# A change to a kernel

A Trainium2 kernel in raw Bass. Each change is traced through the code before it is run; then its result is given, and at the end why.

## The inputs

From the reference program:

~~~python
kernel_name = 'mk_adaln_d2_jaxref_r4_15f364'
~~~

The reference program's inputs, by name, type and shape:

~~~text
L0_attn_x: float32 [2, 1024, 512]
L0_attn_Wk: float32 [64, 512]
L0_attn_Wv: float32 [64, 512]
L0_attn_Wq: float32 [64, 512]
L0_attn_Wa_w: float32 [64, 512]
L0_attn_Wa_b: float32 [64]
L0_attn_lam: float32 [64]
L0_attn_norm_w: float32 [64]
L0_attn_Wo: float32 [512, 64]
L0_ffn_w_gate_up: float32 [4096, 512]
L0_ffn_w_proj: float32 [512, 2048]
L0_c: float32 [2, 512]
L0_wmod: float32 [512, 3072]
L1_attn_time_decay: float32 [512]
L1_attn_time_first: float32 [512]
L1_attn_time_mix_key: float32 [1, 1, 512]
L1_attn_time_mix_value: float32 [1, 1, 512]
L1_attn_time_mix_receptance: float32 [1, 1, 512]
L1_attn_Wk: float32 [512, 512]
L1_attn_Wv: float32 [512, 512]
L1_attn_Wr: float32 [512, 512]
L1_attn_Wo: float32 [512, 512]
L1_ffn_wq_gate: int32 [1408, 512]
L1_ffn_s_gate: float32 [1408]
L1_ffn_wq_up: int32 [1408, 512]
L1_ffn_s_up: float32 [1408]
L1_ffn_wq_down: int32 [512, 1408]
L1_ffn_s_down: float32 [512]
L1_c: float32 [2, 512]
L1_wmod: float32 [512, 3072]
~~~

## The kernel

This version passes the check below. Parts that the changes do not touch are left out, as marked.

~~~python
from contextlib import ExitStack
import concourse.bass as bass
from concourse import mybir
F32 = mybir.dt.float32
BF16 = mybir.dt.bfloat16
F16 = mybir.dt.float16
I32 = mybir.dt.int32
ALU = mybir.AluOpType
ACT = mybir.ActivationFunctionType
AX = mybir.AxisListType
P = 128
B, S, D = 2, 1024, 512
KD = D // P
NS = 64
TG = 512
NJ = TG // P
NG = B * S // TG
GB = S // TG
NT = B * S // P
NC = S // P
H0 = 2048
H1 = 1408
M0, M1 = H0 // P, H1 // P
GROUP = 64
MID = P // 2 - 1
REFINE = 5
SETTLED = 4e-12
SPAN = 2.3e17
HS = 16.0
NSCALE = 64.0
EPS_LN, EPS_RMS0, EPS_F32 = 1e-5, 1e-6, 1.1920928955078125e-07
SURPRISE = 1.0 + 1e-6
NEG_INF = -1e38
class Count:
    def __init__(self, eng, sem, start=0):
        self.eng, self.sem, self.start, self.n = eng, sem, start, 0
    def did(self, ins):
        ins.then_inc(self.sem, 1)
        self.n += 1
    def settle(self):
        self.eng.wait_ge(self.sem, self.start + self.n)
    def link(self, ins):
        self.did(ins)
        self.settle()
# ... lines 45 to 50 stand in the diff
    body(steps - 1, False)
def prepare(nc, dram, keep, ctx):
    MS = 4
    def sb(name, shape, dt):
        return ctx.enter_context(nc.sbuf_tensor(name, shape, dt))
    def pb(name, shape, dt=F32):
        return ctx.enter_context(nc.psum_tensor(name, shape, dt))
    def sem(name):
        return ctx.enter_context(nc.semaphore(name))
    ident, ones, cum, half, mask = keep["ident"], keep["ones"], keep["cum"], keep["half"], keep["mask"]
    groupmean = keep["groupmean"]
    cT = sb("cT", [P, 2, KD, B], F32)
    csilu = sb("csilu", [P, 2, KD, B], F32)
    ctmp = sb("ctmp", [P, 2, KD, B], F32)
    cbc = sb("cbc", [P, 2, KD, B, P], F32)
    wmod = sb("wmod", [P, MS, KD, D], F32)
    gmag = sb("gmag", [P, D], F32)
    gsgn = sb("gsgn", [P, D], F32)
    sdown = sb("sdown", [P, D], F32)
    lam = sb("lam", [P, NS], F32)
    sgu = sb("sgu", [P, 2, M1], F32)
    decay = sb("decay", [P, KD], F32)
# ... lines 73 to 79 stand in the diff
    lam_exp, lam_sig, lam_ln = sem("lam_exp"), sem("lam_sig"), sem("lam_ln")
    dve_steps, decay_exp = sem("dve_steps"), sem("decay_exp")
    sections = [(la, j) for la in range(2) for j in range(6)]
    KIND = {0: 0, 1: 1, 3: 2, 4: 3}
    block = ctx.enter_context(nc.Block())
    @block.sync
    def _(sp):
        for la in range(2):
            sp.dma_start(cT[:, la], dram[f"c{la}"].rearrange("(k p) b -> p k b", p=P)).then_inc(c_in, 16)
        for n, (la, j) in enumerate(sections):
            if n >= MS:
                sp.wait_ge(mod_ps, (n - MS) + 1 + sum(jj in (2, 5) for _, jj in sections[:n - MS + 1]))
            sp.dma_start(wmod[:, n % MS], dram[f"wmod{la}"][:, j * D:(j + 1) * D]
                         .rearrange("(k p) n -> p k n", p=P)).then_inc(wmod_in[n % MS], 16)
        sp.dma_start(keep["w4"][:], dram["w4"].rearrange("(k p) n -> p k n", p=P)).then_inc(kept_in, 16)
        sp.dma_start(keep["wo0"][:], dram["wo0"]).then_inc(kept_in, 16)
        sp.wait_ge(kept_in, 32)
    @block.gpsimd
    def _(pool):
        params = [(lam[:], dram["lam"].partition_broadcast(P)), (keep["bab"][:], dram["wab"].partition_broadcast(P)),
                  (sdown[:], dram["sdown"].partition_broadcast(P)),
                  (keep["normw"][:], dram["normw"].rearrange("(p a) -> p a", a=1)),
                  (sgu[:, 0], dram["sgate"]),
                  (sgu[:, 1], dram["sup"]),
                  (decay[:], dram["decay"]),
                  (keep["first"][:], dram["first"]),
                  (keep["mix"][:], dram["mix"])]
        for dst, src in params:
            pool.dma_start(dst, src).then_inc(params_in, 16)
        nc.gpsimd.memset(ident[:], 0.0).then_inc(consts, 1)
        nc.gpsimd.memset(ones[:], 1.0).then_inc(consts, 1)
        nc.gpsimd.memset(groupmean[:], 1.0 / GROUP).then_inc(consts, 1)
        nc.gpsimd.memset(mask[:], 0.5).then_inc(consts, 1)
        pool.wait_ge(consts, 4)
        nc.gpsimd.affine_select(out=ident[:], in_=ident[:], compare_op=ALU.not_equal, fill=1.0, base=0,
                                pattern=[[-1, P]], channel_multiplier=1).then_inc(consts, 1)
        nc.gpsimd.affine_select(out=half[:, 0:1], in_=ones[:, 0:1], compare_op=ALU.is_ge, fill=0.0, base=MID,
                                pattern=[[0, 1]], channel_multiplier=-1).then_inc(consts, 1)
        nc.gpsimd.affine_select(out=half[:, 1:2], in_=ones[:, 0:1], compare_op=ALU.is_gt, fill=0.0, base=-MID,
                                pattern=[[0, 1]], channel_multiplier=1).then_inc(consts, 1)
        nc.gpsimd.affine_select(out=cum[:], in_=ones[:], compare_op=ALU.is_ge, fill=0.0, base=0,
                                pattern=[[1, P]], channel_multiplier=-1).then_inc(consts, 1)
        nc.gpsimd.affine_select(out=mask[:, 0:2], in_=mask[:, 0:2], compare_op=ALU.is_gt, fill=0.0, base=0,
                                pattern=[[0, 2], [1, P]], channel_multiplier=-1).then_inc(consts, 1)
        nc.gpsimd.affine_select(out=mask[:, 2], in_=mask[:, 2], compare_op=ALU.is_ge, fill=0.0, base=0,
                                pattern=[[1, P]], channel_multiplier=-1).then_inc(consts, 1)
        nc.gpsimd.affine_select(out=groupmean[:, 0:GROUP], in_=groupmean[:, 0:GROUP], compare_op=ALU.is_gt,
                                fill=0.0, base=GROUP, pattern=[[0, GROUP]], channel_multiplier=-1).then_inc(gmean_ready, 1)
        nc.gpsimd.affine_select(out=groupmean[:, GROUP:P], in_=groupmean[:, GROUP:P], compare_op=ALU.is_ge,
                                fill=0.0, base=-GROUP, pattern=[[0, GROUP]], channel_multiplier=1).then_inc(gmean_ready, 1)
    @block.scalar
    def _(act):
        act.wait_ge(c_in, 32)
        nc.scalar.activation(ctmp[:], cT[:], ACT.Tanh, scale=0.5).then_inc(c_tanh, 1)
        act.wait_ge(params_in, 16 * 9)
        nc.scalar.activation(lam[:], lam[:], ACT.Exp, scale=-1.0).then_inc(lam_exp, 1)
# ... lines 136 to 141 stand in the diff
        n_out = 0
        for n, (la, j) in enumerate(sections):
            pe.wait_ge(wmod_in[n % MS], 16 * (n // MS + 1))
            for b in ([None] if j in KIND else range(B)):
                if n_out >= 2:
                    pe.wait_ge(mod_out, n_out - 1)
                dst = ps[n_out % 2]
                if b is None:
                    for f in range(KD):
                        for k in range(KD):
                            mm = nc.tensor.matmul(dst[:, f * B:(f + 1) * B], wmod[:, n % MS, k, f * P:(f + 1) * P],
                                                  csilu[:, la, k, :], start=(k == 0), stop=(k == KD - 1))
                else:
                    for k in range(KD):
                        mm = nc.tensor.matmul(dst[:], cbc[:, la, k, b, :], wmod[:, n % MS, k, :],
                                              start=(k == 0), stop=(k == KD - 1))
                mm.then_inc(mod_ps, 1)
                n_out += 1
        pe.wait_ge(gmean_ready, 2)
    @block.vector
    def _(dve):
        c = Count(dve, dve_steps)
        dve.wait_ge(c_tanh, 1)
        dve.wait_ge(c_in, 32)
        c.link(nc.vector.scalar_tensor_tensor(ctmp[:], ctmp[:], 1.0, cT[:], ALU.add, ALU.mult))
        nc.vector.tensor_scalar(csilu[:], ctmp[:], 0.5, None, ALU.mult).then_inc(c_silu, 1)
        dve.wait_ge(c_silu, 1)
        nc.vector.tensor_copy(cbc[:].rearrange("p l k b n -> p (l k b) n"),
                              csilu[:].rearrange("p l k (b o) -> p (l k b) o", o=1).broadcast_to([P, 2 * KD * B, P])
                              ).then_inc(c_silu, 1)
        dve.wait_ge(lam_exp, 1)
        c.link(nc.vector.tensor_scalar(lam[:], lam[:], 1.0, None, ALU.add))
        nc.vector.reciprocal(lam[:], lam[:]).then_inc(lam_sig, 1)
        dve.wait_ge(lam_sig, 1)
        nc.vector.tensor_scalar(lam[:], lam[:], 1e-8, None, ALU.add).then_inc(lam_sig, 2)
        dve.wait_ge(lam_ln, 1)
        nc.vector.tensor_scalar(keep["loga4"][:], lam[:], 4.0, None, ALU.mult).then_inc(dve_steps, 1)
        c.n += 1
        dve.wait_ge(decay_exp, 1)
        c.did(nc.vector.tensor_scalar(keep["wdecay"][:], decay[:], -1.0, None, ALU.mult))
# ... lines 182 to 205 left out
                    else:
                        last = nc.vector.tensor_scalar(gate, gate, {(0, 2): 1.0, (0, 5): 1.0 / NSCALE, (1, 2): 0.5}[la, j],
                                                       None, ALU.mult)
                    last.then_inc(mod_out, 1)
                n_out += 1
def scan_inputs(nc, dram, keep, scan, ctx):
    def sb(name, shape, dt=F32):
        return ctx.enter_context(nc.sbuf_tensor(name, shape, dt))
    def pb(name, shape, dt=F32):
        return ctx.enter_context(nc.psum_tensor(name, shape, dt))
    def sem(name):
        return ctx.enter_context(nc.semaphore(name))
    x = sb("ln_x", [P, NJ, D])
    taken = sb("ln_taken", [P, 1])
    stats, mv = sb("ln_stats", [P, NJ, 6]), sb("ln_mv", [P, NJ, 2])
    rstd, nmr = sb("ln_rstd", [P, NJ]), sb("ln_nmr", [P, NJ])
    xn = x
    hT = sb("ln_hT", [P, KD, TG])
    sq = sb("kq_sq", [P, NJ, 2, NS])
    norm, inorm, var = sb("kq_norm", [P, NJ, 2]), sb("kq_inorm", [P, NJ, 2]), sb("ln_var", [P, NJ])
    power = sb("power_in", [P, 2 * NJ])
    z, la = sb("gate_z", [P, NJ, NS]), sb("log_alpha", [P, NJ, NS])
    up, upin, down = (sb(n, [P, NJ, NS]) for n in ("up", "upin", "down"))
    lprev, be = upin, z
    kt, qy = sq, sb("qy_tilde", [P, NJ, NS])
    bt = sb("b_tilde", [P, NJ, NS])
    btT = sb("bT", [NS, NJ, P])
    eh = scan["eh"]
    pt = [pb(f"in_t{i}", [P, TG]) for i in range(2)]
    pp = pb("in_proj", [P, NJ, 4 * NS])
    pc = pb("in_cum", [P, TG])[:, 0:NJ * NS].rearrange("p (j d) -> p j d", d=NS)
    pe_sum = pb("in_sum", [P, TG])[0:NS, 0:2 * NJ].rearrange("p (j k) -> p j k", k=2)
    pl = [pb(f"in_l{i}", [P, TG]) for i in range(2)]
    x_in, ln_steps, xn_ready = sem("x_in"), sem("ln_steps"), sem("xn_ready")
    t_full, h_ready, proj = sem("t_full"), sem("h_ready"), sem("proj")
    sq_ready, z_ready, tanh_z, la_ready, cum_ready = (
        sem("sq_ready"), sem("z_ready"), sem("tanh_z"), sem("la_ready"), sem("cum_ready"))
    alpha_ready, lp_ready, exps_ready, tilde_ready = (
        sem("alpha_ready"), sem("lp_ready"), sem("exps_ready"), sem("tilde_ready"))
    kt_full, kt_out, l_full, l_out = sem("kt_full"), sem("kt_out"), sem("l_full"), sem("l_out")
    v_out, bt_kept = sem("v_out"), sem("bt_kept")
    var_ready, rstd_ready, norm_ready, inorm_ready, power_ready = (
        sem("var_ready"), sem("rstd_ready"), sem("norm_ready"), sem("inorm_ready"), sem("power_ready"))
# ... lines 249 to 255 stand in the diff
    def _(sp):
        def load_x(g):
# ... lines 258 to 275 stand in the diff
            nc.vector.memset(taken[:], 0.0)
            for j in range(NJ):
# ... lines 278 to 293 stand in the diff
                                        codes[:, i * CUT:(i + 1) * CUT], 128.0, None, ALU.subtract).then_inc(codes_out, 1)
            dve.wait_ge(proj, g + 1 + 1)
# ... lines 296 to 310 stand in the diff
                                              inorm[:, :, j:j + 1].broadcast_to([P, NJ, NS]), ALU.mult))
            dve.wait_ge(tanh_z, g + 1)
            nc.vector.scalar_tensor_tensor(la[:], z[:], 1.0, keep["loga4"][:].unsqueeze(1).broadcast_to([P, NJ, NS]),
                                           ALU.add, ALU.mult).then_inc(la_ready, 1)
            convert(1)
            dve.wait_ge(la_ready, g + 1)
            dve.wait_ge(cum_ready, g + 1)
            nc.vector.tensor_tensor(lprev[:], pc, la[:], ALU.subtract).then_inc(lp_ready, 1)
            dve.wait_ge(alpha_ready, g + 1)
            c.link(nc.vector.tensor_scalar(be[:], scan["al"][:, bass.ds(g * NJ, NJ)], -1.0, 1.0, ALU.mult, ALU.add))
            dve.wait_ge(exps_ready, g + 2)
            c.link(nc.vector.tensor_tensor(be[:], be[:], down[:], ALU.mult))
            for j in range(2):
                nc.vector.tensor_tensor(kt[:, :, j], scan["kq"][:, bass.ds(g * NJ, NJ), j], upin[:],
                                        ALU.mult).then_inc(tilde_ready, 1)
            nc.vector.tensor_tensor(qy[:], scan["kq"][:, bass.ds(g * NJ, NJ), 1], up[:], ALU.mult).then_inc(tilde_ready, 1)
            dve.wait_ge(bt_kept, g + 1)
            nc.vector.tensor_tensor(bt[:], scan["kq"][:, bass.ds(g * NJ, NJ), 0], be[:],
# ... lines 329 to 343 stand in the diff
        pool.wait_ge(power_ready, 1)
# ... lines 345 to 358 stand in the diff
        def modulated(g):
            b = g // GB
            for k in range(KD):
                act.wait_ge(t_full, g * KD + k + 1 + 1)
                if k == 0:
                    act.wait_ge(proj, g + 1)
# ... lines 365 to 371 stand in the diff
            act.wait_ge(z_ready, g + 1)
# ... lines 373 to 379 stand in the diff
            act.wait_ge(lp_ready, g + 1)
            nc.scalar.activation(up[:], pc, ACT.Exp)
            nc.scalar.activation(down[:], pc, ACT.Exp, scale=-1.0)
            nc.scalar.activation(eh[:, bass.ds(g * NJ, NJ)], pe_sum, ACT.Exp)
            nc.scalar.activation(upin[:], lprev[:], ACT.Exp).then_inc(exps_ready, 1)
            act.wait_ge(tilde_ready, g * 6 + 4 + 1)
            nc.scalar.activation(scan["bt"][:, bass.ds(g * NJ, NJ)], bt[:], ACT.Copy).then_inc(bt_kept, 1)
            for j in range(NJ):
                act.wait_ge(kt_full, g * NJ + j + 1)
                act.wait_ge(l_full, g * NJ + 1)
# ... lines 390 to 396 stand in the diff
            pe.wait_ge(l_out, g * NJ + j - 1 + 1)
        else:
            pe.wait_ge(l_out, g * NJ + 1)
        nc.tensor.matmul(pl[j % 2][:, 0:3 * P], btT[:, j],
                         scan["kqT"][:, bass.ds(g * NJ + j, 1)].rearrange("p o k t -> p (o k t)"),
                         start=True, stop=True).then_inc(l_full, 1)
    @block.tensor
    def _(pe):
        prime(pe, t_full, proj, l_full)
        def feature_major(g, before):
            pe.wait_ge(kt_out, before * NJ + 1)
            pe.wait_ge(xn_ready, g * NJ + NJ)
            for k in range(KD):
                if k >= 2:
                    pe.wait_ge(h_ready, g * KD + k - 1)
                for j in range(NJ):
                    t = nc.tensor.transpose(pt[k % 2][:, j * P:(j + 1) * P], xn[:, j, k * P:(k + 1) * P], keep["ident"][:])
                t.then_inc(t_full, 1)
        def projections(g):
            pe.wait_ge(h_ready, g * KD + KD)
            pe.wait_ge(v_out, g + 1)
            for j in range(NJ):
                for k in range(KD):
                    mm = nc.tensor.matmul(pp[:, j], hT[:, k, j * P:(j + 1) * P], keep["w4"][:, k, :],
                                          start=(k == 0), stop=(k == KD - 1))
# ... lines 422 to 429 stand in the diff
            nc.tensor.matmul(pc.rearrange("p j d -> p (j d)"), keep["cum"][:], la[:].rearrange("p j d -> p (j d)"),
                             start=True, stop=True)
# ... lines 432 to 438 stand in the diff
                if j >= 2:
                    pe.wait_ge(kt_out, g * NJ + j - 1 + 1)
                dst = pt[j % 2][0:NS, :]
                nc.tensor.matmul(dst[:, 0:P], kt[:, j, 0], keep["ident"][:], start=True, stop=True)
                nc.tensor.transpose(dst[:, P:2 * P], kt[:, j, 1], keep["ident"][:])
                nc.tensor.transpose(dst[:, 2 * P:3 * P], qy[:, j], keep["ident"][:])
                nc.tensor.transpose(dst[:, 3 * P:], bt[:, j], keep["ident"][:]).then_inc(kt_full, 1)
# ... lines 446 to 452 stand in the diff
    def pb(name, shape, dt=F32):
        return ctx.enter_context(nc.psum_tensor(name, shape, dt))
    def sem(name):
        return ctx.enter_context(nc.semaphore(name))
    R = REFINE + 1
    state = [sb(f"state{b}", [NS, 2, NS]) for b in range(B)]
    kept = [sb(f"kept{b}", [NS, NS]) for b in range(B)]
    base = [sb(f"base{b}", [P, 2, NS]) for b in range(B)]
    res = [sb(f"res{b}", [P, 2, NS]) for b in range(B)]
    w = [sb(f"gatedw{b}", [P, 2, NS]) for b in range(B)]
    err = [sb(f"err{b}", [P, 1]) for b in range(B)]
    sur = [sb(f"sur{b}", [P, 1]) for b in range(B)]
    esq = [sb(f"esq{b}", [P, NS]) for b in range(B)]
    dw = [sb(f"dw{b}", [P, NS]) for b in range(B)]
    junk = [sb(f"junk{b}", [P, 2, NS]) for b in range(B)]
    g1, gh = sb("g1", [NS, NT]), sb("gh", [NS, NT])
    change, size = sb("change", [P, NT]), sb("size", [P, NT])
    okt, okp = sb("okt", [P, NT]), sb("okp", [P, 4])
    okrow = sb("okrow", [1, 4])
    pr = [pb(f"sc_r{b}", [P, TG])[:, 0:2 * NS].rearrange("p (k d) -> p k d", k=2) for b in range(B)]
    py = [pb(f"sc_y{b}", [P, TG])[:, 0:NS] for b in range(B)]
    ph = [pb(f"sc_h{b}", [P, TG])[0:NS, 0:NS] for b in range(B)]
    ready = sem("scan_ready")
    resid = [sem(f"resid{b}") for b in range(B)]
    res_out = [sem(f"res_out{b}") for b in range(B)]
    squared = [sem(f"squared{b}") for b in range(B)]
    gated = [sem(f"gated{b}") for b in range(B)]
    w_ready = [sem(f"w_ready{b}") for b in range(B)]
    y_full = [sem(f"y_full{b}") for b in range(B)]
    y_out = [sem(f"y_out{b}") for b in range(B)]
    h_full = [sem(f"h_full{b}") for b in range(B)]
    h_out = [sem(f"h_out{b}") for b in range(B)]
    kept_ready = [sem(f"kept_ready{b}") for b in range(B)]
    dw_ready = [sem(f"dw_ready{b}") for b in range(B)]
    checked = [sem(f"checked{b}") for b in range(B)]
    ok_steps, ok_t = sem("ok_steps"), sem("ok_t")
    lt = [sb(f"now_lt{b}", [P, 2, 3, P]) for b in range(B)]
    kqt = [sb(f"now_kqt{b}", [NS, 2, 3, P]) for b in range(B)]
    bts = [sb(f"now_bt{b}", [P, 2, NS]) for b in range(B)]
    loaded = [[sem(f"loaded{b}_{p}") for p in range(2)] for b in range(B)]
    eh = scan["eh"]
    NPC = NC * R
    assert NPC == dram["wt"].shape[0]
    wraw = keep["w4"][:].rearrange("p k n -> p (k n)").rearrange("p (s n) -> p s n", n=D)
    wscale = keep["mask"][:].rearrange("p k n -> p (k n)").bitcast(BF16)[:, 0:D]
    w_taken = sb("w_taken", [P, 1])
    wabs, wsgn, whash = sb("wabs", [P, 3, D], BF16), sb("wsgn", [P, 3, D], BF16), sb("whash", [P, 2, D], BF16)
    def weights(q):
        return keep["wt"][:, bass.ds(q, 1)].rearrange("p o n -> p (o n)")
    pm = pb("mean_ps", [P, D])
# ... lines 503 to 505 left out
        sem(n) for n in ("w_cast", "mean_full", "mean_taken", "w_steps", "w_scaled", "w_pool", "w_done"))
# ... lines 507 to 512 left out
    def _(sp):
        def load(n, p):
            for b in range(B):
                t = n + b * NC
                for dst, src in ((kqt[b], "kqT"), (lt[b], "LT"), (bts[b], "bt")):
                    sp.dma_start(dst[:, p:p + 1], tile(scan[src], t)).then_inc(loaded[b][p], 16)
        def load_piece(i, p, r):
            q = piece(i, p, r)
            sp.wait_ge(w_cast, q * 3 + 3)
            sp.dma_start(wraw[:, r % 2], dram["wt"][(bass.ds(q + 2, 1))].rearrange("o p n -> p (o n)")
                         ).then_inc(wraw_in[r % 2], 16)
        load(0, 0)
        for q in range(2):
            sp.dma_start(wraw[:, q], dram["wt"][q]).then_inc(wraw_in[q], 16)
        load(1, 1)
        with sp.Fori(0, NC // 2 - 1) as i:
            for p in range(2):
                for r in range(R):
                    load_piece(i, p, r)
                for b in range(B):
                    sp.wait_ge(y_full[b], 2 * i + p + 2)
# ... lines 534 to 537 left out
    def _(pool):
        pool.sem_inc(w_done, 2)
        with pool.Fori(0, NC // 2) as i:
# ... lines 541 to 552 left out
    def _(dve):
# ... lines 554 to 556 left out
        c = Count(dve, ready)
# ... lines 558 to 566 left out
        with dve.Fori(0, NC // 2) as i:
# ... lines 568 to 607 left out
        c = Count(dve, ok_steps)
# ... lines 609 to 617 left out
    def _(act):
# ... lines 619 to 627 left out
        def chunks(i, more):
            for p in range(2):
# ... lines 630 to 635 left out
                for r in range(R):
# ... lines 637 to 643 left out
                    if more or (p, r) != (1, R - 1):
# ... lines 645 to 658 left out
        each_group(act, chunks, NC // 2)
    @block.tensor
    def _(pe):
# ... lines 662 to 664 left out
        with pe.Fori(0, NC // 2) as i:
# ... lines 666 to 705 left out
def general_scan(nc, keep, scan, ctx):
# ... lines 707 to 710 left out
    def sem(name):
        return ctx.enter_context(nc.semaphore(name))
# ... lines 713 to 723 left out
        sem(n) for n in ("gs_started", "rows_ready", "cols_full", "cols_ready", "beta_ready"))
    h_ready, read_full, e_ready, err_full, gate_ready, w_ready, diag_ready, spread_full, decay_ready = (
        sem(n) for n in ("h_ready", "read_full", "e_ready", "err_full", "gate_ready", "gw_ready", "diag_ready",
                         "spread_full", "decay_ready"))
# ... lines 728 to 730 left out
    def _(dve):
        with dve.If(dve.value_load(keep["settled"][:]) == 0):
# ... lines 733 to 736 left out
            with dve.Fori(0, NT) as n:
# ... lines 738 to 747 left out
                with dve.Fori(0, P) as t:
# ... lines 749 to 773 left out
    def _(act):
        with act.If(act.value_load(keep["settled"][:]) == 0):
            with act.Fori(0, NT) as n:
                with act.Fori(0, P) as t:
# ... lines 778 to 780 left out
    def _(pe):
        with pe.If(pe.value_load(keep["settled"][:]) == 0):
            ident, ones = keep["ident"], keep["ones"]
            with pe.Fori(0, NT) as n:
# ... lines 785 to 788 left out
                with pe.Fori(0, P) as t:
# ... lines 790 to 805 left out
def groups(nc, dram, keep, ctx):
# ... lines 807 to 810 left out
    def sem(name):
        return ctx.enter_context(nc.semaphore(name))
    ident, ones, modv, gates = keep["ident"], keep["ones"], keep["modv"], keep["gates"]
    x = sb("x", [P, NJ, D])
    taken = sb("g_taken", [P, 1])
    xn = sb("xn", [P, NJ, D])
# ... lines 817 to 824 left out
    keepg, initg = sb("keepg", [P, NG]), sb("initg", [P, NG])
    last = sb("last", [P, KD, 1])
    state = sb("wkv_state", [P, 3, KD])
    xnext = hid[:, M1:M1 + NJ]
# ... lines 829 to 835 left out
    wo = h16[:].rearrange("p s k t -> p (s k t)").bitcast(F32).rearrange("p (k n) -> p k n", n=D)
# ... lines 837 to 845 left out
    x_in, out_done, wo_in = sem("gx_in"), sem("out_done"), sem("wo_in")
    w1_in = [sem(f"w1_in{i}") for i in range(2)]
    t_full, t_free, g_full, g_free, o_full, o_free = (
# ... lines 849 to 858 left out
        sem(n) for n in ("e_in", "e_out", "f_in", "f_out", "r_out", "t2_ready", "run_ready", "den_ready", "rw_ready"))
    pool_steps, r_full, max_ready, ea_in, ratio_ready = (
        sem(n) for n in ("pool_steps", "r_full", "max_ready", "ea_in", "ratio_ready"))
    a_full, a_free, next_done, x_moved, xp_done = (
        sem(n) for n in ("a_full", "a_free", "next_done", "x_moved", "xp_done"))
# ... lines 864 to 872 left out
    G_D1 = G_F1 + M1
    NG5 = G_D1 + NJ
    HID = M0 + M1
    block = ctx.enter_context(nc.Block())
    def reuse(eng, free, g, per, i, ring=2):
        eng.wait_ge(free, g * per + (i - ring + 1 if i >= ring else 0) + 1)
    @block.sync
    def _(sp):
        def load_x(g):
            sp.dma_start(xnext, dram["x"][bass.ds(g * TG, TG), :].rearrange("(j p) d -> p j d", p=P)).then_inc(x_in, 16)
        def group(g, more):
            for m in range(2):
                sp.wait_ge(g_full, g * NG5 + 1)
                sp.dma_start(w1[:, m % 2], dram["w1"][m]).then_inc(w1_in[m % 2], 16)
            sp.wait_ge(g_full, g * NG5 + G_D0 + 1)
            sp.dma_start(wo, dram["wo1"].rearrange("(k p) n -> p k n", p=P)).then_inc(wo_in, 16)
            for m in range(2, KD):
                sp.wait_ge(r_full, g * KD + m - 1)
                sp.dma_start(w1[:, m % 2], dram["w1"][m]).then_inc(w1_in[m % 2], 16)
            if more:
                sp.wait_ge(r_full, g * KD + KD)
                load_x(g + 1)
            sp.wait_ge(x_done, (g + 1) * (NJ + 4))
            sp.dma_start(dram["out"][bass.ds(g * TG, TG), :].rearrange("(j p) d -> p j d", p=P), x[:]).then_inc(out_done, 16)
        sp.sem_inc(out_done, 16)
        load_x(0)
        each_group(sp, group)
        sp.wait_ge(out_done, NG * 16 + 16)
    @block.vector
    def _(dve):
        prime(dve, run_ready, xm_ready, rw_ready, g_free, o_free)
        c0 = Count(dve, steps)
        for b in range(B):
            c0.did(nc.vector.memset(keepg[:, GB * b:GB * b + 1], 0.0))
            c0.did(nc.vector.memset(keepg[:, GB * b + 1:GB * (b + 1)], 1.0))
            c0.did(nc.vector.memset(initg[:, GB * b:GB * b + 1], NEG_INF))
            c0.did(nc.vector.memset(initg[:, GB * b + 1:GB * (b + 1)], 0.0))
        c0.did(nc.vector.memset(last[:], 0.0))
        c0.link(nc.vector.memset(state[:], 0.0))
# ... lines 912 to 916 left out
        def norm_stats(c, x):
            for j in range(NJ):
                c.did(nc.vector.bn_stats(stats[:, j], x[:, j]))
            norm_finish(c)
# ... lines 921 to 927 left out
        def norm_rows(c, roots, x):
            root_done(roots)
            c.link(nc.vector.scalar_tensor_tensor(nmr[:], mv[:, :, 0], -1.0, rstd[:], ALU.mult, ALU.mult))
            for j in range(NJ):
                nc.vector.tensor_scalar(xn[:, j], x[:, j], rstd[:, j:j + 1], nmr[:, j:j + 1],
                                        ALU.mult, ALU.add).then_inc(xn_ready, 1)
        def first_steps(g, c, roots):
# ... lines 935 to 943 left out
            def attention(j):
                if j == 0:
                    dve.wait_ge(x_in, 16 * g + 16)
# ... lines 947 to 954 left out
            return {1: y_squares, 2: y_rows, 5: lambda: (attention(0), attention(1)),
                    6: lambda: (attention(2), attention(3)),
                    8: lambda: norm_stats(c, xnext), 9: lambda: norm_rows(c, roots, xnext)}
        for _, step in sorted(first_steps(0, c0, [0]).items()):
            step()
        base = c0.n
        def group(g, more):
            b = g // GB
            c = Count(dve, steps, g * STEPS + base)
            roots = [g * ROOTS + 2]
            def residual_shared(first, n, gate):
# ... lines 966 to 979 left out
                norm_rows(c, roots, x)
# ... lines 981 to 990 left out
            def swiglu(layer, first_g, first_o, mt, between):
                h0 = g * HID + (M0 if layer else 0)
                for m in range(mt):
                    u = first_g + m
                    if layer == 0 and m == M1:
# ... lines 996 to 1004 left out
                hs = H1 if layer else H0
# ... lines 1006 to 1081 left out
            swiglu(1, G_F1, O_F1, M1, first_steps(g + 1, c, roots) if more else {})
            residual(g * NG5 + G_D1, 3, rtok)
            if more:
                assert c.n == STEPS, c.n
        each_group(dve, group)
    @block.gpsimd
    def _(pool):
# ... lines 1089 to 1100 left out
        def group(g, more):
# ... lines 1102 to 1150 left out
            squares(1, M1, accs[1], (2, 9) if more else ())
            if more:
                parts(g + 1, 0)
        ahead = [0]
        root(ahead)
        root(ahead)
        parts(0, 0)
        each_group(pool, group)
    @block.scalar
    def _(act):
        prime(act, t_free)
        def y_columns(g):
            act.wait_ge(t_full, g * NT5 + 1)
            nc.scalar.activation(ynT, pt[0][0:NS, :], ACT.Copy, scale=keep["normw"][:]).then_inc(t_free, 1)
        def modulated(g, i, layer, kind, split):
# ... lines 1166 to 1170 left out
            for k in range(KD):
                act.wait_ge(t_full, g * NT5 + T_LN[i] + k + 1)
# ... lines 1173 to 1178 left out
        def group(g, more):
# ... lines 1180 to 1206 left out
            swiglu(0, G_F0, M0, {M1 - NJ + j: lambda j=j: move_x(j) for j in range(NJ)})
# ... lines 1208 to 1224 left out
            if more:
                swiglu(1, G_F1, M1, {5: lambda: y_columns(g + 1)}, next_modulated)
            else:
                swiglu(1, G_F1, M1, {})
        y_columns(0)
        modulated(0, 0, 0, 2, True)
        each_group(act, group)
    @block.tensor
    def _(pe):
        prime(pe, g_full)
        def feature_major(g, i, ks=range(KD)):
            for k in ks:
# ... lines 1237 to 1242 left out
                t.then_inc(t_full, 1)
        def y_transposes(g):
# ... lines 1245 to 1248 left out
            t.then_inc(t_full, 1)
# ... lines 1250 to 1256 left out
        def group(g, more):
# ... lines 1258 to 1316 left out
                            pe.wait_ge(xm_ready, (g * 3 + i) * KD + k + 2)
                        mm = nc.tensor.matmul(dst, w1[:, m % 2, i, k], xmix[:, i, k], start=(k == 0), stop=(k == KD - 1))
                    if i:
                        mm.then_inc(r_full if i == 2 else g_full, 1)
            pe.wait_ge(wo_in, g * 16 + 16)
            pe.wait_ge(g_free, g * NG5 + G_S8 + 1)
            for k in range(KD):
                pe.wait_ge(rw_ready, g * KD + k + 2)
                for j in range(NJ):
                    mm = nc.tensor.matmul(pd[j], rw[:, k, j * P:(j + 1) * P], wo[:, k, :],
                                          start=(k == 0), stop=(k == KD - 1))
                    if k == KD - 1:
                        mm.then_inc(g_full, 1)
            feature_major(g, 2)
            between, behind = {}, None
            if more:
                between = {4: lambda: y_transposes(g + 1), 6: lambda: attention(g + 1, (0, 1)),
                           7: lambda: attention(g + 1, (2, 3)), 10: lambda: feature_major(g + 1, 0, (0, 1))}
                behind = lambda: feature_major(g + 1, 0, (2, 3))
            swiglu(1, G_F1, O_F1, M1, keep["wgu1"], keep["wdown1"], accs[1], between, behind)
        y_transposes(0)
        attention(0, range(NJ))
        feature_major(0, 0)
        each_group(pe, group)
STEPS = 83
_INS = ["x", "w4", "lam", "wab", "normw", "wo0", "wt", "c0", "wmod0", "decay", "first", "mix", "w1", "wo1",
        "codes", "sgate", "sup", "sdown", "c1", "wmod1"]
def build(nc, dram):
    with ExitStack() as whole:
        def sb(name, shape, dt=F32):
            return whole.enter_context(nc.sbuf_tensor(name, shape, dt))
        keep = {
            "ident": sb("ident", [P, P]), "ones": sb("ones", [P, P]),
            "normw": sb("normw", [NS, 1]), "wo0": sb("wo0", [NS, D]),
            "sgate1": sb("sgate1", [P, M1]), "sgu1": sb("sgu1", [P, M1]), "wdecay": sb("wdecay", [P, KD]),
            "first": sb("first", [P, KD]), "mix": sb("mix", [P, 3, KD]), "modv": sb("modv", [P, 8, KD, B]),
            "gates": sb("gates", [P, 4, B, D]), "y": sb("y", [P, NT, NS]), "settled": sb("settled", [1, 1], I32),
            "wt": sb("wt", [P, KD * 2 * H0 // D + M0, D], BF16),
            "wi": sb("wi", [P, NG, (KD * 2 * H1 + M1 * D) // NG], F16),
        }
# ... lines 1357 to 1362 stand in the diff
        with ExitStack() as early:
            def esb(name, shape, dt=F32):
                return early.enter_context(nc.sbuf_tensor(name, shape, dt))
            keep.update({"groupmean": esb("groupmean", [P, P], BF16), "cum": esb("cum", [P, P]), "half": esb("half", [P, 2]), "mask": esb("mask", [P, 3, P]),
                         "bab": esb("bab", [P, NS]), "loga4": esb("loga4", [P, NS]), "w4": esb("w4", [P, KD, 4 * NS])})
            with ExitStack() as ctx:
                prepare(nc, dram, keep, ctx)
            scan = {"kqT": esb("kqT", [NS, NT, 3, P]), "LT": esb("LT", [P, NT, 3, P]), "bt": esb("bt", [P, NT, NS]),
                    "kq": esb("kq", [P, NT, 2, NS]), "al": esb("al", [P, NT, NS]), "v": esb("v", [P, NT, NS]),
                    "eh": esb("eh", [NS, NT, 2]), "span": esb("span", [P, 2 * NG])}
            with ExitStack() as ctx:
                scan_inputs(nc, dram, keep, scan, ctx)
            with ExitStack() as ctx:
                surprise_scan(nc, dram, keep, scan, ctx)
            with ExitStack() as ctx:
                general_scan(nc, keep, scan, ctx)
        with ExitStack() as ctx:
            groups(nc, dram, keep, ctx)
def kernel(**inputs):
    import numpy as _np
    import concourse.bacc as _bacc
    from concourse import mybir as _mybir
    from concourse.bass_utils import run_bass_kernel_spmd as _run
    a = {n: _np.asarray(v) for n, v in inputs.items()}
    kt = D // 128
    def by_tile(w):
        return w.reshape(kt, 128, kt, 128).transpose(0, 3, 2, 1)
    def columns(v):
        return _np.moveaxis(v.reshape(*v.shape[:-1], -1, 128), -1, 0)
    def rows(w):
        return w.reshape(-1, 128, w.shape[1]).transpose(1, 0, 2).reshape(128, -1)
    def pieces(w):
        return w.reshape(-1, 128, w.shape[1] // D, D).transpose(0, 2, 1, 3).reshape(-1, 128, D)
    arrays = {
        "x": a["L0_attn_x"].reshape(B * S, D),
        "w4": _np.concatenate([a["L0_attn_Wk"], a["L0_attn_Wq"], a["L0_attn_Wv"], a["L0_attn_Wa_w"]], 0).T,
        "lam": a["L0_attn_lam"], "wab": a["L0_attn_Wa_b"], "normw": a["L0_attn_norm_w"], "wo0": a["L0_attn_Wo"].T,
        "wt": _np.concatenate([pieces(a["L0_ffn_w_gate_up"].T), pieces(a["L0_ffn_w_proj"].T)], 0),
        "c0": a["L0_c"].T, "wmod0": a["L0_wmod"], "c1": a["L1_c"].T, "wmod1": a["L1_wmod"],
        "decay": columns(a["L1_attn_time_decay"]), "first": columns(a["L1_attn_time_first"]),
        "mix": columns(_np.stack([a[f"L1_attn_time_mix_{n}"].reshape(D) for n in ("key", "value", "receptance")])),
        "w1": _np.stack([by_tile(a[f"L1_attn_{n}"]) for n in ("Wk", "Wv", "Wr")], 2),
        "wo1": a["L1_attn_Wo"].T,
        "codes": _np.concatenate([rows(_np.concatenate([a["L1_ffn_wq_gate"].T, a["L1_ffn_wq_up"].T], 1)),
                                  rows(a["L1_ffn_wq_down"].T)], 1).reshape(128, NG, -1).transpose(1, 0, 2),
# ... lines 1408 to 1410 left out
    dram, fed = {}, {}
    for name in _INS:
        v = _np.ascontiguousarray(arrays[name])
        fed[f"in_{name}"] = v
        dram[name] = nc.dram_tensor(f"in_{name}", v.shape, _mybir.dt.from_np(v.dtype), kind="ExternalInput").ap()
    dram["out"] = nc.dram_tensor("out_0", (B * S, D), F32, kind="ExternalOutput").ap()
    build(nc, dram)
    r = _run(nc, [fed], core_ids=[0])
    return r.results[0]["out_0"].reshape(B, S, D)
~~~

## The check

Each version is built for the chip and then run in the instruction-level simulator with its race detector on. The run must end, and the outputs must be finite and agree with the reference within bounds. A version can fail by a data race, a semaphore race, a deadlock, NaN or inf, wrong values, a read of memory that it has not written, or a refusal by the build. The simulator fills memory that was never written with NaN and refuses most reads of bytes that still belong to an earlier tile. The race detector takes semaphore waits and drains, with what follows from them, as order. Queue order serves between TensorE's matmuls and transposes, except in the row-tile case below; on another engine it does not order a compute instruction's write after an earlier compute instruction's read, whatever the distance. It also counts as data races, when nothing orders them, two engines on one PSUM bank and 32-partition quadrant, reads included; two matmuls from different row tiles of one tiling mode into one bank and quadrant; and two Pool instructions in which different Q7 cores both read or both write the same 16 partitions, the cores being counted from each operand's start partition. A wait on an engine's compute instruction covers its earlier compute instructions. Most reads of SBUF or PSUM bytes last written under another tensor's name are refused, padding included.

## Change 1, to the kernel above

~~~diff
--- before.py
+++ after.py
@@ -45,6 +45,11 @@
 def prime(eng, *sems):
     for s in sems:
         eng.sem_inc(s, 1)
+def each_group_ahead(eng, body):
+    with eng.Fori(0, NG - 2) as g:
+        body(g, 2)
+    body(NG - 2, 1)
+    body(NG - 1, 0)
 def each_group(eng, body, steps=NG):
     with eng.Fori(0, steps - 1) as g:
         body(g, True)
@@ -73,7 +78,7 @@
     ps = [pb(f"prep_ps{i}", [P, D]) for i in range(2)]
     params_in, c_in = sem("params_in"), sem("c_in")
     wmod_in = [sem(f"wmod_in{i}") for i in range(MS)]
-    kept_in = sem("kept_in")
+    kept_in, rows_in = sem("kept_in"), sem("rows_in")
     consts, gmean_ready = sem("consts"), sem("gmean_ready")
     c_tanh, c_silu = sem("c_tanh"), sem("c_silu")
     mod_ps, mod_out = sem("mod_ps"), sem("mod_out")
@@ -136,6 +141,10 @@
         nc.scalar.activation(decay[:], decay[:], ACT.Exp).then_inc(decay_exp, 1)
         act.wait_ge(lam_sig, 3)
         nc.scalar.activation(lam[:], lam[:], ACT.Ln).then_inc(lam_ln, 1)
+        for g in range(2):
+            act.dma_start(keep["x_first"][:, g], dram["x"][g * TG:(g + 1) * TG, :].rearrange("(j p) d -> p j d", p=P)
+                          ).then_inc(rows_in, 16)
+        act.wait_ge(rows_in, 32)
     @block.tensor
     def _(pe):
         pe.wait_ge(c_silu, 2)
@@ -249,7 +258,7 @@
     LN = 14
     CODES = keep["wi"].shape[2]
     CUT = CODES // 3
-    codes = keep["wt"][:].rearrange("p a b -> p (a b)").bitcast(I32)[:, 0:CODES]
+    codes = keep["codes"]
     codes_in, codes_out = sem("codes_in"), sem("codes_out")
     block = ctx.enter_context(nc.Block())
     @block.sync
@@ -258,18 +267,18 @@
             sp.dma_start(x[:], dram["x"][bass.ds(g * TG, TG), :].rearrange("(j p) d -> p j d", p=P)).then_inc(x_in, 16)
         def load_codes(g):
             sp.dma_start(codes, dram["codes"][bass.ds(g, 1)].rearrange("o p n -> p (o n)")).then_inc(codes_in, 16)
-        load_x(0)
         load_codes(0)
-        with sp.Fori(0, NG - 1) as g:
-            sp.wait_ge(t_full, (g + 1) * KD + 1)
-            load_x(g + 1)
+        with sp.Fori(0, NG - 2) as g:
+            sp.wait_ge(t_full, (g + 2) * KD + 1)
+            load_x(g + 2)
             sp.wait_ge(codes_out, (g + 1) * 3)
             load_codes(g + 1)
+        sp.wait_ge(codes_out, (NG - 1) * 3)
+        load_codes(NG - 1)
     @block.vector
     def _(dve):
         prime(dve, tilde_ready, v_out, l_out)
-        def norm_stats(c, g):
-            dve.wait_ge(x_in, 16 * g + 16)
+        def norm_stats(c, x):
             for j in range(NJ):
                 c.did(nc.vector.bn_stats(stats[:, j], x[:, j]))
             c.settle()
@@ -278,16 +287,19 @@
                 c.did(nc.vector.bn_aggr(mv[:, j], stats[:, j]))
             c.settle()
             nc.vector.tensor_scalar(var[:], mv[:, :, 1], EPS_LN, None, ALU.add).then_inc(var_ready, 1)
-        def norm_rows(c, g):
+        def norm_rows(c, g, x):
             dve.wait_ge(rstd_ready, g + 1)
             c.link(nc.vector.scalar_tensor_tensor(nmr[:], mv[:, :, 0], -1.0, rstd[:], ALU.mult, ALU.mult))
             for j in range(NJ):
                 nc.vector.tensor_scalar(xn[:, j], x[:, j], rstd[:, j:j + 1], nmr[:, j:j + 1],
                                         ALU.mult, ALU.add).then_inc(xn_ready, 1)
         c0 = Count(dve, ln_steps)
-        norm_stats(c0, 0)
-        norm_rows(c0, 0)
-        def group(g, more):
+        norm_stats(c0, keep["x_first"][:, 0])
+        norm_rows(c0, 0, keep["x_first"][:, 0])
+        norm_stats(c0, keep["x_first"][:, 1])
+        dve.wait_ge(t_full, KD + 1)
+        norm_rows(c0, 1, keep["x_first"][:, 1])
+        def group(g, ahead):
             c = Count(dve, ln_steps, g * LN + c0.n)
             def convert(i):
                 nc.vector.tensor_scalar(keep["wi"][:, bass.ds(g, 1), i * CUT:(i + 1) * CUT].rearrange("p o n -> p (o n)"),
@@ -296,15 +308,11 @@
             nc.vector.tensor_tensor(z[:], pp[:, :, 3 * NS:], keep["bab"][:].unsqueeze(1).broadcast_to([P, NJ, NS]),
                                     ALU.add).then_inc(z_ready, 1)
             nc.vector.tensor_copy(scan["v"][:, bass.ds(g * NJ, NJ)], pp[:, :, 2 * NS:3 * NS]).then_inc(v_out, 1)
-            if more:
-                norm_stats(c, g + 1)
             dve.wait_ge(sq_ready, g + 1)
             c.link(nc.vector.tensor_reduce(norm[:], sq[:], AX.X, ALU.add))
             nc.vector.tensor_scalar(norm[:], norm[:], 1e-24, None, ALU.max).then_inc(norm_ready, 1)
             dve.wait_ge(codes_in, g * 16 + 16)
             convert(0)
-            if more:
-                norm_rows(c, g + 1)
             dve.wait_ge(inorm_ready, g + 1)
             for j in range(2):
                 c.did(nc.vector.tensor_tensor(scan["kq"][:, bass.ds(g * NJ, NJ), j], pp[:, :, j * NS:(j + 1) * NS],
@@ -329,15 +337,20 @@
                                     ALU.mult).then_inc(tilde_ready, 1)
             nc.vector.tensor_reduce(scan["span"][:, bass.ds(2 * g, 1)], upin[:], AX.XY, ALU.max).then_inc(tilde_ready, 1)
             nc.vector.tensor_reduce(scan["span"][:, bass.ds(2 * g + 1, 1)], down[:], AX.XY, ALU.max).then_inc(tilde_ready, 1)
+            if ahead == 2:
+                dve.wait_ge(x_in, g * 16 + 16)
+                norm_stats(c, x)
             convert(2)
+            if ahead == 2:
+                norm_rows(c, g + 2, x)
             for j in range(NJ):
                 dve.wait_ge(l_full, g * NJ + j + 2)
                 nc.vector.tensor_tensor(scan["LT"][:, bass.ds(g * NJ + j, 1)].rearrange("p o k t -> p (o k) t"),
                                         pl[j % 2][:, 0:3 * P].rearrange("p (k t) -> p k t", t=P),
                                         keep["mask"][:], ALU.mult).then_inc(l_out, 1)
-            if more:
+            if ahead == 2:
                 assert c.n == LN, c.n
-        each_group(dve, group)
+        each_group_ahead(dve, group)
     @block.gpsimd
     def _(pool):
         nc.gpsimd.memset(power[:], -0.5).then_inc(power_ready, 1)
@@ -345,14 +358,15 @@
         def layer_norm_root(g):
             pool.wait_ge(var_ready, g + 1)
             nc.gpsimd.tensor_tensor(rstd[:], var[:], power[:, 0:NJ], ALU.pow).then_inc(rstd_ready, 1)
-        def group(g, more):
-            if more:
-                layer_norm_root(g + 1)
+        def group(g, ahead):
             pool.wait_ge(norm_ready, g + 1)
             nc.gpsimd.tensor_tensor(inorm[:], norm[:], power[:].rearrange("p (j k) -> p j k", k=2), ALU.pow
                                     ).then_inc(inorm_ready, 1)
+            if ahead == 2:
+                layer_norm_root(g + 2)
         layer_norm_root(0)
-        each_group(pool, group)
+        layer_norm_root(1)
+        each_group_ahead(pool, group)
     @block.scalar
     def _(act):
         prime(act, bt_kept, kt_out, exps_ready)
@@ -365,7 +379,7 @@
                 nc.scalar.activation(hT[:, k], pt[k % 2][:], ACT.Identity, scale=keep["modv"][:, 1, k, bass.ds(b, 1)],
                                      bias=keep["modv"][:, 0, k, bass.ds(b, 1)]).then_inc(h_ready, 1)
         modulated(0)
-        def group(g, more):
+        def group(g, ahead):
             act.wait_ge(v_out, g + 2)
             nc.scalar.activation(sq[:].rearrange("p j k d -> p j (k d)"), pp[:, :, 0:2 * NS],
                                  ACT.Square).then_inc(sq_ready, 1)
@@ -373,7 +387,7 @@
             nc.scalar.activation(z[:], z[:], ACT.Tanh, scale=0.5).then_inc(tanh_z, 1)
             act.wait_ge(la_ready, g + 1)
             nc.scalar.activation(scan["al"][:, bass.ds(g * NJ, NJ)], la[:], ACT.Exp).then_inc(alpha_ready, 1)
-            if more:
+            if ahead:
                 modulated(g + 1)
             act.wait_ge(cum_ready, g + 1)
             act.wait_ge(tilde_ready, g * 6 + 1)
@@ -390,7 +404,7 @@
                 nc.scalar.activation(scan["kqT"][:, bass.ds(g * NJ + j, 1)].rearrange("p o k t -> p (o k t)"),
                                      pt[j % 2][0:NS, 0:3 * P], ACT.Copy)
                 nc.scalar.activation(btT[:, j], pt[j % 2][0:NS, 3 * P:], ACT.Copy).then_inc(kt_out, 1)
-        each_group(act, group)
+        each_group_ahead(act, group)
     def lmat(pe, g, j):
         pe.wait_ge(kt_out, g * NJ + j + 2)
         if j >= 2:
@@ -422,8 +436,8 @@
             mm.then_inc(proj, 1)
         feature_major(0, 0)
         projections(0)
-        def group(g, more):
-            if more:
+        def group(g, ahead):
+            if ahead:
                 feature_major(g + 1, g)
             pe.wait_ge(la_ready, g + 1)
             pe.wait_ge(exps_ready, g + 1)
@@ -432,7 +446,7 @@
             for j in range(NJ):
                 mm = nc.tensor.matmul(pe_sum[:, j], la[:, j], keep["half"][:], start=True, stop=True)
             mm.then_inc(cum_ready, 1)
-            if more:
+            if ahead:
                 projections(g + 1)
             pe.wait_ge(tilde_ready, g * 6 + 4 + 1)
             for j in range(NJ):
@@ -446,7 +460,7 @@
                 if j >= 1:
                     lmat(pe, g, j - 1)
             lmat(pe, g, NJ - 1)
-        each_group(pe, group)
+        each_group_ahead(pe, group)
 def surprise_scan(nc, dram, keep, scan, ctx):
     def sb(name, shape, dt=F32):
         return ctx.enter_context(nc.sbuf_tensor(name, shape, dt))
@@ -1357,6 +1371,9 @@
         split = KD * 2 * H0 // D
         keep["wgu"] = keep["wt"][:, 0:split].rearrange("p (k o) n -> p k (o n)", k=KD)
         keep["wproj"] = keep["wt"][:, split:]
+        place, codes = keep["wt"][:].rearrange("p a b -> p (a b)").bitcast(F32), (KD * 2 * H1 + M1 * D) // NG
+        keep["codes"] = place[:, 0:codes].bitcast(I32)
+        keep["x_first"] = place[:, codes:codes + 2 * NJ * D].rearrange("p (g j d) -> p g j d", g=2, d=D)
         wi, split = keep["wi"][:].rearrange("p g n -> p (g n)"), KD * 2 * H1
         keep["wgu1"] = wi[:, 0:split].rearrange("p (k n) -> p k n", k=KD)
         keep["wdown1"] = wi[:, split:].rearrange("p (m n) -> p m n", n=D)
~~~

### Trace

1. The hunks in order.
 - `each_group_ahead`: a loop over g in 0..NG-3 with `body(g, 2)`, then `body(NG - 2, 1)` and `body(NG - 1, 0)`.
 - `prepare`: a new semaphore `rows_in`; ScalarE issues two DMAs into `keep["x_first"]`.
 - `scan_inputs`: `codes` becomes `keep["codes"]`. The SP loop drops `load_x(0)`, loads x two groups ahead, and loads the last codes after the loop.
 - VectorE: `norm_stats`/`norm_rows` take an x argument, lose the inner `x_in` wait, run twice in the prologue with `c0`, and inside `group` sit after the span reductions for `ahead == 2` only. The assert on `LN` is under `ahead == 2`.
 - Pool: two roots in the prologue, then root g+2 in group g.
 - ScalarE and TensorE: `more` becomes `ahead`, used as a truth value.
 - `build`: views `codes` and `x_first` over `wt`.

2. Views. NG = 2048/512 = 4, NJ = 4, KD = 4. `wt` has 4·4096/512 + 16 = 48 rows of 512 bf16, which is 12288 fp32 per partition. `codes` = (4·2816 + 11·512)/4 = 16896/4 = 4224, and `x_first` covers 4224 to 8320. It fits and is disjoint from the codes. `"p (g j d) -> p g j d"` with g=2 and d=512 gives j=4. `CUT` = 1408, unchanged.

3. Who writes `x_first` before it is read? `act.dma_start(keep["x_first"][:, g], ...)` runs in `prepare`, through the same tensor `wt`. ScalarE then does `act.wait_ge(rows_in, 32)`, and two DMAs of 16 make 32. Both have landed before ScalarE leaves its part of the block, and the reads are in the next block. The DMAs are on an HWDGE queue, SBUF-bound, fp32 to fp32: legal.

4. Prologue on VectorE. `norm_stats(c0, x_first 0)` makes 4 + 4 counts, then `var_ready` = 1. Pool's `layer_norm_root(0)` gives `rstd_ready` = 1. `norm_rows` adds 1 count and raises `xn_ready` to 4. The second `norm_stats` raises `var_ready` to 2. Can Pool's root 1 overwrite `rstd` while rows 0 still read it? Root 1 waits for `var_ready` 2, raised by a VectorE instruction after those readers, and such a wait covers them. Can rows 1 overwrite `xn` or `nmr` too early? `dve.wait_ge(t_full, KD + 1)` is 5: prime gives 1 and `feature_major(0, 0)` gives 4. That needs `xn_ready` 4, so the readers of `nmr` are done too. Closed. After the prologue `c0.n` = 2·(4+4+1) = 18 and `ln_steps` = 18.

5. SP loads. For g=0, `t_full` >= 2·4+1 = 9 means group 1's transposes are done; then x for group 2 is loaded and `x_in` = 16. For g=1, `t_full` >= 13, x for group 3, `x_in` = 32. Codes: 0 before the loop, 1 after `codes_out` 3, 2 after 6, 3 after 9. VectorE in group 0 waits for `x_in` 16, and in group 1 for 32. Is there a cycle? The x wait in group 0 needs `feature_major(1, 0)` on TensorE in group 0. That needs `xn_ready` 8 (prologue), `kt_out` 1 (prime) and `h_ready` from `modulated(1)`, which ScalarE reaches after `la_ready` 1. VectorE raised that earlier in the group. The codes wait comes after `load_x` in program order, so `convert(2)` is not needed for it. Closed.

6. Reuse inside group g (0 or 1). `var` is written after the previous `rstd_ready` wait, `mv` after the linked `nmr`, and `stats` after a settled `bn_aggr`. `nmr` is rewritten after `x_in`, which follows `t_full`, which follows all earlier `xn` rows. Pool in group 0 does `inorm`, then root 2, waiting for `var_ready` 3; VectorE gives that late in group 0 without needing Pool beyond `inorm_ready` 1. In group 1 it is 4. No cycle.

7. The `ln_steps` ledger for a group with `ahead == 2`. The calls on `c` are: `link` on `norm` 1; two `did` on `kq`, 2; two `link` on `be`, 2; `bn_stats` 4; `bn_aggr` 4; `nmr` 1. Together 14, equal to `LN = 14`, so the assert holds when built. Moving the stats does not change this, and the order within the group stays consistent with Python's count.
 - group 0: start = 0·14 + 18 = 18, ends at 32.
 - group 1: start = 14 + 18 = 32, ends at 46.
 - group 2 (`body(NG - 2, 1)`): start = 28 + 18 = 46. The real value is 46, so its waits for 47 and upwards are met.

8. How many counts does group 2 give? With `ahead` = 1, both `if ahead == 2:` blocks are skipped, so `bn_stats`, `bn_aggr` and `nmr` (9 counts) are absent. Only 1 + 2 + 2 = 5 remain, and `ln_steps` ends at 51. The assert is skipped as well, so nothing at build time notices.

9. Group 3 (`body(NG - 1, 0)`): `c = Count(dve, ln_steps, g * LN + c0.n)` starts at 42 + 18 = 60. The first use is `c.link(nc.vector.tensor_reduce(norm[:], sq[:], AX.X, ALU.add))`. It raises `ln_steps` to 52, then `settle` waits for 61. Does anything else raise `ln_steps`? It is named only in `Count(dve, ln_steps)` and this `Count`, both on VectorE, and VectorE now stands at the wait. `prime` takes other semaphores. The value stays at 52 and VectorE never moves on. Previously the only short group was the last, so nothing came after it to use a wrong start; now the short group 2 has a successor.

10. Does group 3 get as far as that link? Its earlier waits: `proj` needs 5, and `projections(3)` runs in TensorE's group 2, where `ahead` = 1 is true. `feature_major(3, 2)` needs `xn_ready` 16, given by rows 3 in group 1. `sq_ready` 4 comes from ScalarE's group 3, which needs `v_out` 5: prime 1 plus four. All are met, so the hang is reached.

11. After the link, VectorE never issues `norm_ready` 4. Pool's group 3 waits for it for ever. ScalarE can do `tanh_z`, then waits for `la_ready` 4, and TensorE waits for `la_ready` 4 too. SP finishes its loads. The block cannot end.

12. Other remaining places. Codes 3 lands after `codes_out` 9, with no reader left for codes 2. The final weights written over `wt` in `surprise_scan` come after this block. No race turned up in the earlier trips of steps 4 to 6.

13. Weighing. The one fault is the `ln_steps` start of group 3: a wait for 61 against a value that stops at 52, certain on every schedule. The views, the early x rows and the two-ahead loads close. The run is forecast to stop in a deadlock in `scan_inputs`, with VectorE in its last group.

Verdict before the run: it deadlocks (chance of passing: 2 in 100).

### Result

The version deadlocked.

~~~text
DeadlockException: Deadlock detected!
simulate(): machine quiescent with 13 timeline(s) still parked — deadlock:
  Core 0: DVE waits for an instruction of its own.
  The program has branches, so an instruction said to be still to come may never run.
  Core 0: DVE is stuck at I-745 (TensorScalarPtr, kernel.py:313): ln_steps (Sem120) is 52 and must be >= 61. DVE I-749 (TensorTensor, kernel.py:318) would add 1, but comes 2 instructions after this wait, on the same engine; 3 more instructions would add to it.
  Core 0: PL is stuck at I-805 (TensorTensor, kernel.py:363): norm_ready (Sem142) is 3 and must be >= 4. DVE I-745 (TensorScalarPtr, kernel.py:313) would add 1, but DVE is stuck at it.
  Core 0: S
~~~

## Trying a fix

Steps 7 to 9 found this fault. The message has DVE stuck at I-745 with `ln_steps` at 52 where 61 is needed: the start of 60 plus one, against 51 plus one really counted. PL at I-805, short of `norm_ready` 4, only follows; the text is cut after that.

~~~diff
--- before.py
+++ after.py
@@ -301,5 +301,6 @@
         norm_rows(c0, 1, keep["x_first"][:, 1])
         def group(g, ahead):
-            c = Count(dve, ln_steps, g * LN + c0.n)
+            absent = 2 * NJ + 1
+            c = Count(dve, ln_steps, g * LN + (c0.n - (0 if ahead else absent)))
             def convert(i):
                 nc.vector.tensor_scalar(keep["wi"][:, bass.ds(g, 1), i * CUT:(i + 1) * CUT].rearrange("p o n -> p (o n)"),
@@ -349,6 +350,5 @@
                                         pl[j % 2][:, 0:3 * P].rearrange("p (k t) -> p k t", t=P),
                                         keep["mask"][:], ALU.mult).then_inc(l_out, 1)
-            if ahead == 2:
-                assert c.n == LN, c.n
+            assert c.n == LN - (0 if ahead == 2 else absent), c.n
         each_group_ahead(dve, group)
     @block.gpsimd
~~~

Group 3 now starts at 42 + 18 - 9 = 51, the value group 2 leaves, so its first settle asks for 52. Groups 0 to 2 keep 18, 32 and 46. The widened assert expects 14, 14, 5 and 5 counts at build time. No instruction moves and no space is added. What remains is a race or a value fault that the deadlock hid in the last group or later; the walk through buffers and codes shows none, so passing is likely. Chance of passing: 90 in 100.

The patched version passed the check.

The pass confirms the start of 51 for group 3 and that no further fault hid behind the deadlock in the simulator; the patched version was not run on a chip. The patch cures the fault: every wait stays, with its target corrected, and nothing of the change is given up. The widened assert guards the counts at build time and was not tested alone; groups 0 and 1 share one traced body, so it is evaluated three times.

## Why change 1 failed

The deciding rule comes from the code: a `wait_ge` whose target no reachable increment supplies never passes. `c = Count(dve, ln_steps, g * LN + c0.n)` is right only if every earlier group adds `LN`. Before the change only the last group was short, so no later start depended on its count. A chip's VectorE would hang at the same wait; this is not run.

The trace in hindsight. The forecast was right, and steps 7 to 9 decided it. The message settles that group 3 reaches the wait, as step 10 argued, and confirms step 11's claim for Pool. Step 12's remark on the weights written over `wt` rests on left-out lines of `surprise_scan`. The same layout, loads and prologue stand in the patched version, which passed, so the doubts of steps 3 to 6 are settled for the simulator.

To carry over. When work is moved so that a peeled loop tail has more than one trip, and semaphore targets are computed as trips times a constant, recount the increments of each short trip and the start of every trip after it. An assert under the full-trip condition does not check the short ones.
